# A change to a kernel

A Trainium2 kernel in raw Bass. Each change is traced through the code before it is run; then its result is given, and at the end why.

## The inputs

From the reference program:

~~~python
kernel_name = 'mk_gnn_resnorm_d4_gnn_r32_6cab62'
~~~

The reference program's inputs, by name, type and shape:

~~~text
x: float32 [3125, 16]
src: int32 [103125]
dst: int32 [103125]
edge_attr_16: float32 [103125, 16]
edge_type_8: int32 [103125]
edge_type_90: int32 [103125]
edge_weight: float32 [103125]
L0_gnn_weight: float32 [16]
L0_gnn_self_loop_weight: float32 []
L1_gnn_W_l: float32 [16, 16]
L1_gnn_b_l: float32 [16]
L1_gnn_W_r: float32 [16, 16]
L2_gnn_edge_emb: float32 [8, 256]
L2_gnn_w_ih: float32 [48, 16]
L2_gnn_w_hh: float32 [48, 16]
L2_gnn_b_ih: float32 [48]
L2_gnn_b_hh: float32 [48]
L3_gnn_Ws: float32 [16, 16]
L3_gnn_Wa: float32 [1, 48]
L3_gnn_weight: float32 [30, 16, 16]
L3_gnn_w_comp: float32 [90, 30]
~~~

## The kernel

This version passes the check below. Parts that the changes do not touch are left out, as marked.

~~~python
import concourse.bass as bass
from concourse import mybir
from contextlib import ExitStack
NODES, EDGES, D = 3125, 103125, 16
P = 128
HI = -(-NODES // P)
GROUPS = 5
BLOCKS = HI // GROUPS
SPAN = BLOCKS * P
PADDED = HI * P
TILES = -(-EDGES // P)
T = 13
FULL = EDGES // (P * T) * T
TAIL = EDGES - FULL * P
BATCHES = TILES // T
TURNS = BATCHES // 2
TYPES, RELS, BASES = 8, 90, 30
PARTS = 3
ROW3 = D + 1
CUT = 30
COLS = [PARTS * D + 1, PARTS * D, PARTS * D, PARTS * 2 * D]
STRIDE = [256, 256, 256, 512]
BANKS = [3, 3, 3, 5]
STAGES = 8
EPS = 1e-5
BY_DMA = [5, 5, 7, 7]
PICKS = [T - n for n in BY_DMA]
PICKED = max(PICKS)
TYPED = max(PICKS[2:])
BY_ACT = [12, 10, T, T]
PICK_BANKS = [2, 2, 1, 1]
PICK_STEP = [128, 128, 80, 80]
CODES = [1, 1, 2, 2]
GD = GROUPS * D
STEP2 = -(-NODES * 2 * P * T // EDGES)
STEP1 = STEP2 // 2
MARGIN = (P - STEP1) // 2
SPREAD = MARGIN + PADDED + 1
class Steps:
    def __init__(self, sem):
        self.sem, self.base, self.at, self.turn = sem, 0, 0, None
    def mark(self, ins):
        ins.then_inc(self.sem, 1)
        self.at += 1
    def value(self):
        return self.base + self.at + (0 if self.turn is None else self.turn)
def gnn_kernel(nc, a, tables, out):
    fp32, bf16, fp16, i32 = mybir.dt.float32, mybir.dt.bfloat16, mybir.dt.float16, mybir.dt.int32
    ALU, ACT, AX = mybir.AluOpType, mybir.ActivationFunctionType, mybir.AxisListType
    assert BATCHES * T == TILES and TURNS * 2 == BATCHES and BLOCKS * GROUPS == HI
    with ExitStack() as ctx:
        def sb(name, shape, dt=fp32):
            return ctx.enter_context(nc.sbuf_tensor(name, shape, dt))
        def sem(name):
            return ctx.enter_context(nc.semaphore(name))
        rows = [sb(f"row_number{k}", [P, TILES]) for k in range(3)]
        code = sb("code", [P, TILES])
# ... lines 58 to 67 left out
        own_codes = sb("own_codes", [P, 2, T])
# ... lines 69 to 86 left out
        at = (PICKED + 2 * TYPED) * P
        type_lookup = moving[:, 1, at:at + 2 * TYPED * P].rearrange("p (q e) -> p q e", q=2)
        at += 2 * TYPED * P
        distance = moving[:, 1, at:at + T * P]
        gates = moving[:, 0, 0:2 * HI * 4 * D].bitcast(fp32).rearrange("p (h c) -> p h c", h=HI)
        type_f = [moving[:].rearrange("p q c -> p (q c)")[:, 2 * k * TILES:2 * (k + 1) * TILES].bitcast(fp32) for k in range(2)]
        source_x = sb("source_x", [P, TYPED, D])
        source_tmp = sb("source_tmp", [P, TYPED, D])
        type_raw = [sb("emb_rows", [TYPES, D * D]), sb("wrel_by_rel", [RELS, D * D])]
        type_rest = sb("type_rest", [RELS, D * D])
        type_parts = [sb("emb_parts", [TYPES, PARTS, D * D], bf16), sb("wrel_parts", [RELS, PARTS, D * D], bf16)]
        spread = sb("spread", [P, SPREAD])
        xparts = sb("xparts", [P, BLOCKS, PARTS, GD], bf16)
        fold = sb("fold", [COLS[0], D + 1])
        block_code = sb("block_code", [P, GROUPS])
        bounds = sb("bounds", [P, 2])
        ones = sb("ones", [P, 1])
# ... lines 104 to 140 left out
        wrel_rows = sb("wrel_rows", [RELS, D * D])
        wrel = sb("wrel", [D, RELS, ROW3])
# ... lines 143 to 148 left out
        sums = ctx.enter_context(nc.psum_tensor("sums", [P, 5 * 512], fp32))
        nodes = ctx.enter_context(nc.psum_tensor("nodes", [P, 3, 512], fp32))
        cleared = sem("cleared")
        loaded = {n: sem(f"loaded_{n}") for n in ("dst", "src", "w", "types", "attr", "weights")}
# ... lines 153 to 174 left out
        wrel_out = sem("wrel_out")
        wrel_saved = sem("wrel_saved")
        wrel_loaded = sem("wrel_loaded")
# ... lines 178 to 196 left out
        by_rel_loaded = sem("by_rel_loaded")
# ... lines 198 to 209 left out
        def sums_of(layer):
            return sums[:, 0:BLOCKS * STRIDE[layer]].rearrange("p (j c) -> p j c", j=BLOCKS)
        def by_group(t):
            return t.rearrange("p (a j) d -> p j a d", j=BLOCKS)
        def part_of(layer, lo):
            c = COLS[layer]
            return sums_of(layer)[:, :, 0:GROUPS * c].rearrange("p j (a c) -> p j a c", a=GROUPS)[:, :, :, lo:lo + D]
        x = cat[:, :, 0:D]
        XPOSE = -(-HI // 4)
        GATES = -(-HI // 8)
# ... lines 220 to 225 left out
        def picked_rows(layer, q):
            at, n, step = 512 * PICK_BANKS[layer] * q, PICKS[layer], PICK_STEP[layer]
            return sums[:, at:at + n * step].rearrange("p (t c) -> p t c", t=n)[:, :, 0:GD]
        matrices = sums[:, 1024:1024 + TYPED * D * D]
        def lookup_of(layer):
            return lookup if layer < 2 else lookup_typed
        def windows_of(layer):
            return near_onehot if layer < 2 else near_onehot32
        def near_width(layer):
            return (COLS[0], COLS[1], D, 2 * D)[layer]
        def message32(layer, q):
            d = near_width(layer)
            return parts[:, q, 0:2 * T * d].bitcast(fp32).rearrange("p (t d) -> p t d", t=T)
        def window_sums(q, c):
            return nodes[0:c, q, 0:P]
        def folded(h, d):
            at = 512 * (h // T) + d * (h % T) if d == 2 * D else d * h
            return sums[:, at:at + d]
        def bank(name):
            return nodes[:, fill_no[name] % 3, :]
        def four(g):
            return range(4 * g, min(4 * g + 4, HI))
        block = ctx.enter_context(nc.Block())
        @block.sync
        def _(sp):
            def load_edges(tile, name, s, width=1):
                sp.dma_start(tile[:, 0:FULL * width], a[name]).then_inc(s, 16)
                whole = TAIL // T
                sp.dma_start(tile[0:whole, FULL * width:TILES * width],
                             a[name + "_tail"][0:whole * T * width].rearrange("(p t) -> p t", p=whole)).then_inc(s, 16)
                sp.dma_start(tile[whole:whole + 1, FULL * width:(FULL + TAIL - whole * T) * width],
                             a[name + "_tail"][whole * T * width:TAIL * width].rearrange("(p t) -> p t", p=1)).then_inc(s, 16)
# ... lines 258 to 264 left out
            w = [(l0_w[:], a["L0_gnn_weight"].partition_broadcast(P)),
                 (l0_self[:], a["L0_gnn_self_loop_weight"].partition_broadcast(P)),
                 (l1_w[0:D, :], a["W_rT"]), (l1_w[D:2 * D, :], a["W_lT"]),
                 (l1_b[:], a["L1_gnn_b_l"].partition_broadcast(P)),
                 (emb[:], a["L2_gnn_edge_embT"]),
                 (gate_w[0:D, 0:2 * D], a["w_hhT"][:, 0:2 * D]), (gate_w[0:D, 3 * D:4 * D], a["w_hhT"][:, 2 * D:3 * D]),
                 (gate_w[D:2 * D, 0:3 * D], a["w_ihT"]),
                 (b_ih[:], a["L2_gnn_b_ih"].partition_broadcast(P)), (b_hh[:], a["L2_gnn_b_hh"].partition_broadcast(P)),
                 (type_raw[0][:], a["L2_gnn_edge_emb"]),
                 (ws[:], a["L3_gnn_Ws"]), (waT[:], a["WaT"]), (compT[:], a["w_compT"]), (bases[:], a["bases"])]
            for dst, src in w:
                sp.dma_start(dst, src).then_inc(loaded["weights"], 16)
            load_edges(edge_i["type8"], "edge_type_8", loaded["types"])
            load_edges(edge_i["type90"], "edge_type_90", loaded["types"])
            load_edges(attr[:].rearrange("p t d -> p (t d)"), "edge_attr_16", loaded["attr"], D)
            sp.wait_ge(wrel_out, 1)
            sp.dma_start(tables["wrel"].rearrange("(i r o) -> r i o", i=D, r=RELS),
                         wrel_rows[:].rearrange("r (i o) -> r i o", i=D)).then_inc(wrel_saved, 16)
            sp.wait_ge(wrel_saved, 16)
            sp.dma_start(wrel[:, :, 0:D], tables["wrel"].rearrange("(r i o) -> i r o", r=RELS, i=D)).then_inc(wrel_loaded, 16)
            sp.dma_start(type_raw[1][:], tables["wrel"].rearrange("(r c) -> r c", r=RELS)).then_inc(by_rel_loaded, 16)
            whole = TILES // P
            for k in range(3):
                sp.wait_ge(codesT_part, 2 * (k + 1))
                codes = tables["codes"][k * TILES * P:(k + 1) * TILES * P].rearrange("(t p) -> t p", p=P)
                sp.dma_start(codes[0:whole * P, :].rearrange("(c t) p -> t c p", t=P), codesT[:, k, 0:whole, :]).then_inc(codesT_saved, 16)
                sp.dma_start(codes[whole * P:TILES, :], codesT[0:TILES - whole * P, k, whole, :]).then_inc(codesT_saved, 16)
# ... lines 292 to 295 left out
            def send_codes(layer):
                n = PICKS[layer] * P
                def send(b, q):
                    at = b * (T * P) + BY_DMA[layer] * P
                    sp.dma_start(code_all[:, q, 0:n], tables["codes"][bass.ds(at, n)].partition_broadcast(P)).then_inc(code_all_ready[q], 16)
                    if CODES[layer] == 2:
                        at = at + (layer - 1) * TILES * P
                        sp.dma_start(type_all[:, q, 0:n], tables["codes"][bass.ds(at, n)].partition_broadcast(P)).then_inc(code_all_ready[q], 16)
                if layer:
                    sp.wait_ge(lookup_ready, layer * BATCHES)
                send(0, 0)
                send(1, 1)
                with sp.Fori(0, TURNS - 1) as i:
                    for q in range(2):
                        sp.wait_ge(lookup_ready, i * 2 + (layer * BATCHES + q + 1))
                        send(i * 2 + 2 + q, q)
            with sp.If_eq(is_far, 0):
                send_codes(0)
            sp.wait_ge(cat_ready, 1)
            sp.dma_start(tables["rows1"].rearrange("(h p) d -> p h d", p=P), x).then_inc(table1_saved, 16)
            with sp.If_eq(is_far, 0):
                send_codes(1)
            sp.wait_ge(wrel_ready, 1)
            sp.dma_start(tables["wrel_split"].rearrange("i (k c) -> i k c", k=PARTS), wrel_split).then_inc(wrel_parked, 16)
            sp.wait_ge(wrel_parked, 16)
            sp.wait_ge(table_staged, 1)
            sp.dma_start(tables["rows2"].rearrange("(h p t) d -> p h (t d)", p=P, t=TYPES), table2).then_inc(table2_saved, 16)
            with sp.If_eq(is_far, 0):
                send_codes(2)
            sp.wait_ge(cat_ready, 4)
            split = tables["wrel_split"].rearrange("i (k c) -> i k c", k=PARTS)
            for k in range(PARTS):
                for part in range(2):
                    at = (part * PARTS + k) * D
                    sp.dma_start(w_parts12[at:at + D, :], split[:, part, :]).then_inc(wrel_stacked, 16)
                sp.dma_start(w_part3[k * D:(k + 1) * D, :], split[:, 2, :]).then_inc(wrel_stacked, 16)
            rows3 = tables["rows3"].rearrange("(h p r) d -> h p (r d)", p=P, r=RELS)
# ... lines 333 to 343 left out
        def _(pool):
            nc.gpsimd.iota(count_i[:], pattern=[[1, BLOCKS * P]], base=0, channel_multiplier=0).then_inc(iota_done, 1)
            nc.gpsimd.iota(diff[:], pattern=[[1, P]], base=0, channel_multiplier=-1,
                           allow_small_or_imprecise_dtypes=True).then_inc(iota_done, 1)
            nc.gpsimd.iota(starts, pattern=[[STEP2, TURNS], [STEP1, 2], [0, T]], base=-MARGIN,
                           channel_multiplier=0).then_inc(starts_done, 1)
            pool.wait_ge(far_ready, 1)
            is_far = pool.alloc_register("is_far_pool")
            pool.reg_load(is_far, far[0:1, 0:1])
            def gather(layer, tiles, near):
                table = (a["x"], tables["rows1"], tables["rows2"], tables["rows3"])[layer]
                width = ROW3 if layer == 3 else D
# ... lines 356 to 378 left out
        def _(act):
            def evacuate(name, dst, src, done, value):
                act.wait_ge(filled, fill_no[name] + 1)
                nc.scalar.copy(dst, src).then_inc(done, 1)
                act.wait_ge(done, value)
                act.sem_inc(emptied[fill_no[name] % 3], 1)
            def transpose_out(step, rows, base):
                for g in range(XPOSE):
                    n = 128 * len(four(g))
                    evacuate(f"{step}_xpose{g}", catT[0:rows, 512 * g:512 * g + n],
                             bank(f"{step}_xpose{g}")[0:rows, 0:n], catT_ready, base + g + 1)
            near = Steps(near_act_step)
            def near_feed(layer):
                numbers = rows[max(0, layer - 1)]
                def fill(b, q):
                    near.mark(nc.scalar.copy(row_ring[:, q, :], numbers[:, bass.ds(b * T, T)]))
                    near.mark(nc.scalar.copy(code_ring[:, q, :], code[:, bass.ds(b * T, T)]))
                    act.wait_ge(near.sem, near.value())
                    act.sem_inc(ring_ready, 1)
                def windows(b, q):
                    act.wait_ge(added, b + (layer * BATCHES + 1))
                    n = BY_ACT[layer]
                    for t in range(n):
                        last = nc.scalar.activation(distance[:, t * P:(t + 1) * P], count[:, 0:P], ACT.Abs,
                                                    bias=code_ring[:, q, t:t + 1], scale=-1.0)
                    near.mark(last)
                    act.wait_ge(near.sem, near.value())
                    nc.scalar.activation(windows_of(layer)[:, q, 0:n, :].rearrange("p t c -> p (t c)"), distance[:, 0:n * P], ACT.Relu,
                                         bias=1.0, scale=-1.0).then_inc(windows_ready, 1)
# ... lines 408 to 421 left out
            def feed(layer):
                with act.If_eq(is_far, 0):
                    near_feed(layer)
                with act.Else():
                    far_feed(layer)
            def far_feed(layer):
                numbers = rows[max(0, layer - 1)]
                with act.Fori(0, TURNS) as i:
                    for q in range(2):
                        act.wait_ge(taken, i * 2 + (layer * BATCHES + q + 1))
                        nc.scalar.copy(row_ring[:, q, :], numbers[:, bass.ds(i * (2 * T) + q * T, T)]).then_inc(act_step, 1)
                        nc.scalar.copy(code_ring[:, q, :], code[:, bass.ds(i * (2 * T) + q * T, T)]).then_inc(act_step, 1)
                        act.wait_ge(act_step, i * 4 + (layer * 2 * BATCHES + 2 * q + 2))
                        act.sem_inc(ring_ready, 1)
            def root(k):
                act.wait_ge(var_ready, k)
                nc.scalar.activation(var[:], var[:], ACT.Sqrt, bias=eps[:], scale=1.0 / D).then_inc(std_ready, 1)
            evacuate("wrel", wrel_rows[:], bank("wrel")[0:RELS, 0:D * D], wrel_out, 1)
            def codes_out(k):
                last, n = TILES % P, -(-TILES // P) - 5
                evacuate(f"codes{k}_0", codesT[:, k, 0:4, :].rearrange("t c p -> t (c p)"), bank(f"codes{k}_0"), codesT_part, 2 * k + 1)
                b = bank(f"codes{k}_1")
                act.wait_ge(filled, fill_no[f"codes{k}_1"] + 1)
                nc.scalar.copy(codesT[:, k, 4:4 + n, :].rearrange("t c p -> t (c p)"), b[:, 0:n * P])
                nc.scalar.copy(codesT[0:last, k, 4 + n, :], b[0:last, n * P:(n + 1) * P]).then_inc(codesT_part, 1)
                act.wait_ge(codesT_part, 2 * k + 2)
                act.sem_inc(emptied[fill_no[f"codes{k}_1"] % 3], 1)
# ... lines 449 to 489 left out
        def _(dve):
            step = Steps(dve_step)
            def link(ins):
                step.mark(ins)
                dve.wait_ge(step.sem, step.value())
            V = nc.vector
            for n in ("src", "type8", "type90"):
# ... lines 497 to 515 left out
            link(V.tensor_copy(fold[:, D:D + 1], ident[0:COLS[0], COLS[0] - 1:COLS[0]]))
            dve.wait_ge(loaded["dst"], 48)
            link(V.tensor_copy(dst_f, edge_i["dst"]))
            dve.wait_ge(starts_done, 1)
# ... lines 520 to 525 left out
            def split_by_span(f, group, rest):
                link(V.tensor_scalar(group, f, float(SPAN), None, ALU.is_ge))
                for k in range(2, GROUPS):
                    link(V.scalar_tensor_tensor(group, f, float(SPAN * k), group, ALU.is_ge, ALU.add))
                link(V.scalar_tensor_tensor(rest, group, -float(SPAN), f, ALU.mult, ALU.add))
            dve.wait_ge(loaded["src"], 48)
            link(V.tensor_copy(rows[0][:], edge_i["src"]))
            split_by_span(rows[0][:], src_a, src_code)
            dve.sem_inc(edges_ready[2], 1)
            split_by_span(dst_f, dst_a, code[:])
            def empty(name, ins_of):
                dve.wait_ge(filled, fill_no[name] + 1)
                link(ins_of(bank(name)))
                dve.sem_inc(emptied[fill_no[name] % 3], 1)
# ... lines 540 to 552 left out
            dve.sem_inc(edges_ready[0], 1)
            dve.wait_ge(loaded["types"], 96)
            V.scalar_tensor_tensor(rows[1][:], rows[0][:], float(TYPES), edge_i["type8"], ALU.mult, ALU.add)
            link(V.scalar_tensor_tensor(rows[2][:], rows[0][:], float(RELS), edge_i["type90"], ALU.mult, ALU.add))
            dve.sem_inc(edges_ready[1], 1)
            V.tensor_copy(type_f[0], edge_i["type8"])
            link(V.tensor_copy(type_f[1], edge_i["type90"]))
            dve.sem_inc(types_ready, 1)
            dve.wait_ge(loaded["weights"], 16 * 16)
            link(V.tensor_copy(wa_wide[:], waT[:].unsqueeze(2).to_broadcast([D, 3, P])))
            dve.sem_inc(wide_ready, 1)
            V.tensor_tensor(gate_b[:, 0:2 * D], b_ih[:, 0:2 * D], b_hh[:, 0:2 * D], ALU.add)
            V.tensor_copy(gate_b[:, 2 * D:3 * D], b_ih[:, 2 * D:3 * D])
            link(V.tensor_copy(gate_b[:, 3 * D:4 * D], b_hh[:, 2 * D:3 * D]))
            empty("score_w", lambda b: V.tensor_copy(score_w[:], b[0:D, 0:1]))
            empty("score_wide", lambda b: V.tensor_copy(score_wide[:].rearrange("p k d -> p (k d)"), b[:, 0:3 * D]))
            dve.wait_ge(by_rel_loaded, 16)
            for k, n in enumerate((TYPES, RELS)):
                raw = type_raw[k][:] if k == 0 else type_raw[k][:].rearrange("r (i o) -> r o i", i=D)
                left = type_rest[0:n, :]
                if k == 1:
                    left = left.rearrange("r (o i) -> r o i", i=D)
                part = [type_parts[k][:, m, :] if k == 0 else type_parts[k][:, m, :].rearrange("r (o i) -> r o i", i=D)
                        for m in range(PARTS)]
                link(V.tensor_copy(part[0], raw))
                link(V.tensor_tensor(left, raw, part[0], ALU.subtract))
                link(V.tensor_copy(part[1], left))
                link(V.tensor_tensor(part[2], left, part[1], ALU.subtract))
            dve.wait_ge(filled, fill_no["codes2_1"] + 1)
            dve.wait_ge(loaded["attr"], 48)
            dve.wait_ge(loaded["w"], 48)
            dve.wait_ge(x_loaded, 32)
            dve.sem_inc(taken, 2)
            dve.sem_inc(picked_taken, 2)
            dve.sem_inc(matrices_taken, 1)
            dve.sem_inc(window_taken, 2)
            def tiles_of(b, lo=0, hi=T):
                return bass.ds(b * T + lo, hi - lo)
            def own_score_product(b):
                return V.tensor_tensor(attr_tmp[:], attr[:, tiles_of(b), :],
                                       score_wide[:, 1, :].unsqueeze(1).to_broadcast([P, T, D]), ALU.mult)
            def own_score_sum(b):
                return V.tensor_reduce(attr_score[:, tiles_of(b)], attr_tmp[:], AX.X, ALU.add)
            def cut_message(layer, b, q, wait_rows, step, between, done):
                gap = [0]
                def link(ins):
                    step.mark(ins)
                    value = step.value()
                    between(gap[0])
                    gap[0] += 1
                    dve.wait_ge(step.sem, value)
                c, d = COLS[layer], 2 * D if layer == 3 else D
                par = parts[:, q, 0:T * c].rearrange("p (t c) -> p t c", t=T)
# ... lines 606 to 628 left out
            def count_column():
                for q in range(2):
                    V.memset(parts[:, q, 0:T * COLS[0]].rearrange("p (t c) -> p t c", t=T)[:, :, COLS[0] - 1], 1.0)
            def loop_of(step, turns, body):
                step.base, step.at = step.base + step.at, 0
                kind, layer = body.layer_kind
                probe = marks_of[body.layer_kind] + (2 if kind == "near" and BY_ACT[layer] < T else 0)
                with dve.Fori(0, turns) as i:
                    step.turn = i * probe
                    body(i)
                assert step.at == probe, (body.layer_kind, step.at)
                step.base, step.at, step.turn = step.base + turns * probe, 0, None
            def far_scatter(layer):
                c = COLS[layer]
                def turn(i):
                    for q in range(2):
                        b = i * 2 + q
                        now = b + (layer * BATCHES + 1)
                        dve.wait_ge(ring_ready, now)
                        dve.wait_ge(added, now)
                        for t in range(T):
                            V.tensor_scalar(onehot[:, q, t, :], count[:], code_ring[:, q, t:t + 1], None, ALU.is_equal)
                        par = cut_message(layer, b, q,
                                          lambda: dve.wait_ge(gathered[layer][q], i * (16 * T) + 16 * T), away,
                                          lambda n: None, None)
                        V.tensor_tensor(moving[:, q, 0:T * GROUPS * c].rearrange("p (t a c) -> p t a c", t=T, a=GROUPS),
                                        par.unsqueeze(2).to_broadcast([P, T, GROUPS, c]),
                                        in_group[:, tiles_of(b), :].unsqueeze(3).to_broadcast([P, T, GROUPS, c]),
                                        ALU.mult).then_inc(moving_ready, 1)
                if layer == 0:
                    count_column()
                turn.layer_kind = ("far", layer)
                loop_of(away, TURNS, turn)
                dve.wait_ge(sums_ready, layer + 1)
                step_ = away
                d = 2 * D if layer == 3 else D
                def link(ins):
                    step_.mark(ins)
                    dve.wait_ge(step_.sem, step_.value())
                for dst, lo in ((agg, 0), (agg2, D))[:2 if layer == 3 else 1]:
                    link(V.tensor_copy(by_group(dst[:]), part_of(layer, lo)))
                    for k in range(1, PARTS):
                        link(V.tensor_tensor(by_group(dst[:]), by_group(dst[:]), part_of(layer, lo + k * d), ALU.add))
                if layer == 0:
                    counts = sums_of(0)[:, :, 0:GROUPS * COLS[0]].rearrange("p j (a c) -> p j a c", a=GROUPS)[:, :, :, COLS[0] - 1]
                    link(V.tensor_copy(inv_count[:].rearrange("p (a j) -> p j a", j=BLOCKS), counts))
                dve.sem_inc(sums_taken, 1)
            def near_scatter(layer):
                c, by_dma, n = near_width(layer), BY_DMA[layer], PICKS[layer]
                per_load = 16 * CODES[layer]
                loads = sum(16 * k * TURNS for k in CODES[:layer])
                types = (TYPES, RELS)[layer - 2]
                lookups = BLOCKS + CODES[layer] - 1
                by_act = BY_ACT[layer]
                source, source_t = source_x[:, 0:min(n, TYPED), :], source_tmp[:, 0:min(n, TYPED), :]
                prod = product[:, 0:n * D * D] if layer >= 2 else None
                mats = matrices[:, 0:n * D * D] if layer >= 2 else None
                gaps = {0: 6, 1: 5, 2: 6, 3: 5}[layer]
                def link(ins):
                    near.mark(ins)
                    dve.wait_ge(near.sem, near.value())
                def look_up(b, q, turn, lo=0, hi=lookups):
                    if lo == 0 and hi:
                        dve.wait_ge(code_all_ready[q], turn * per_load + (loads + per_load))
                    for k in range(lo, hi):
                        if k < BLOCKS:
                            last = V.tensor_scalar(lookup_of(layer)[:, q, k, 0:n * P], code_all[:, q, 0:n * P],
                                                   block_code[:, k:k + 1], None, ALU.is_equal)
                        else:
                            last = V.tensor_scalar(type_lookup[0:types, q, 0:n * P], type_all[0:types, q, 0:n * P],
                                                   block_code[0:types, 0:1], None, ALU.is_equal)
                        if k == lookups - 1:
                            last.then_inc(lookup_ready, 1)
                def send(b, q, turn, following):
                    def some(k):
                        for t in range(by_act + k * (T - by_act) // gaps, by_act + (k + 1) * (T - by_act) // gaps):
                            V.tensor_scalar(near_onehot[:, q, t, :], count[:, 0:P], own_codes[:, q, t:t + 1], None, ALU.is_equal)
                        if following:
                            look_up(b + 2, q, turn + 1, -(-k * lookups // gaps), -(-(k + 1) * lookups // gaps))
                    def link(ins, k):
                        near.mark(ins)
                        value = near.value()
                        if k is not None:
                            some(k)
                        dve.wait_ge(near.sem, value)
                    now = b + (layer * BATCHES + 1)
                    if by_act < T:
                        link(V.tensor_copy(own_codes[:, q, by_act:T], code[:, tiles_of(b, by_act)]), None)
                    dve.wait_ge(picked, now)
                    mask = masked[:, 0:n * GD]
                    V.tensor_tensor(mask.rearrange("p (t a d) -> p t a d", t=n, a=GROUPS),
                                    picked_rows(layer, q).rearrange("p t (a d) -> p t a d", a=GROUPS),
                                    in_group[:, tiles_of(b, by_dma), :].unsqueeze(3).to_broadcast([P, n, GROUPS, D]),
                                    ALU.mult).then_inc(picked_taken, 1)
                    some(0)
                    dve.wait_ge(picked_taken, now + 2)
                    row = gathered_rows[:, q, by_dma:T, 0:D] if layer < 2 else source
                    link(V.tensor_reduce(row, mask.rearrange("p (t a d) -> p t d a", t=n, a=GROUPS), AX.X, ALU.add), 1)
                    used = 2
                    if layer >= 2:
                        if layer == 3:
                            near.mark(V.tensor_tensor(source_t, source,
                                                      score_wide[:, 0, :].unsqueeze(1).to_broadcast([P, n, D]), ALU.mult))
                        dve.wait_ge(matrices_ready, b + ((layer - 2) * BATCHES + 1))
                        V.tensor_tensor(prod.rearrange("p (t o i) -> p t o i", t=n, o=D),
                                        mats.rearrange("p (t o i) -> p t o i", t=n, o=D),
                                        source.unsqueeze(2).to_broadcast([P, n, D, D]), ALU.mult).then_inc(matrices_taken, 1)
                        some(2)
                        dve.wait_ge(matrices_taken, b + ((layer - 2) * BATCHES + 2))
                        if layer == 3:
                            near.mark(V.tensor_reduce(gathered_rows[:, q, by_dma:T, D], source_t, AX.X, ALU.add))
                        msg = message32(layer, q)
                        link(V.tensor_reduce(msg[:, by_dma:T, 0:D],
                                             prod.rearrange("p (t o i) -> p t o i", t=n, o=D), AX.X, ALU.add), 3)
                        if layer == 2:
                            link(own_score_product(b), 4)
                            near.mark(own_score_sum(b))
                        dve.wait_ge(gathered[layer][q], turn * (16 * by_dma) + 16 * by_dma)
                        if layer == 3:
                            near.mark(V.tensor_tensor(score[:], gathered_rows[:, q, :, D], attr_score[:, tiles_of(b)], ALU.add))
                        link(V.tensor_copy(msg[:, 0:by_dma, 0:D], gathered_rows[:, q, 0:by_dma, 0:D]), gaps - 1)
                        dve.sem_inc(taken, 1)
                        if layer == 2:
                            dve.sem_inc(moving_ready, 1)
                        else:
                            V.tensor_tensor(msg[:, :, D:2 * D], msg[:, :, 0:D], score[:].unsqueeze(2).to_broadcast([P, T, D]),
                                            ALU.mult).then_inc(moving_ready, 1)
                        return
                    cut_message(layer, b, q, lambda: dve.wait_ge(gathered[layer][q], turn * (16 * by_dma) + 16 * by_dma), near,
                                lambda k: some(used + k), moving_ready)
                def add_window(b, q, turn):
                    dve.wait_ge(added, b + (layer * BATCHES + 3))
                    at = bass.ds(turn * STEP2 + q * STEP1, P)
                    V.tensor_tensor(spread[0:c, at], spread[0:c, at], window_sums(q, c), ALU.add).then_inc(window_taken, 1)
# ... lines 763 to 776 left out
                def turn(i):
                    for q in range(2):
                        add_window(i * 2 + q, q, i)
                        send(i * 2 + 2 + q, q, i + 1, True)
# ... lines 781 to 805 left out
            def scatter(layer):
                with dve.If_eq(is_far, 0):
                    near_scatter(layer)
                with dve.Else():
                    far_scatter(layer)
            def wide(t, n=D):
                return t.unsqueeze(1).to_broadcast([P, HI, n])
            def each(t):
                return t.unsqueeze(2).to_broadcast([P, HI, D])
            def norm(layer, ready):
                link(V.tensor_reduce(mean[:], y[:], AX.X, ALU.add))
                link(V.tensor_scalar(mean[:], mean[:], 1.0 / D, None, ALU.mult))
                link(V.tensor_tensor(y[:], y[:], each(mean[:]), ALU.subtract))
                link(V.tensor_tensor(square[:], y[:], y[:], ALU.mult))
                V.tensor_reduce(var[:], square[:], AX.X, ALU.add).then_inc(var_ready, 1)
                dve.wait_ge(std_ready, layer + 1)
                link(V.reciprocal(mean[:], var[:]))
                link(V.tensor_tensor(x, y[:], each(mean[:]), ALU.mult))
                if ready:
                    dve.sem_inc(cat_ready, 1)
# ... lines 826 to 832 left out
            link(V.tensor_tensor(y[:], agg[:], x, ALU.add))
            norm(0, 1)
            scatter(1)
            link(V.tensor_tensor(cat[:, :, D:2 * D], agg[:], each(inv_count[:]), ALU.mult))
            dve.sem_inc(cat_ready, 1)
            link(V.tensor_tensor(agg[:], x, wide(l1_b[:]), ALU.add))
            empty("l1_linear", lambda b: V.tensor_tensor(y[:].rearrange("p h d -> p (h d)"), b[:, 0:HI * D],
                                                         agg[:].rearrange("p h d -> p (h d)"), ALU.add))
            norm(1, 3)
            dve.wait_ge(wrel_loaded, 16)
            link(V.tensor_copy(wrel[:, :, D:ROW3], score_w[:].unsqueeze(1).to_broadcast([D, RELS, 1])))
            whole = wrel[:].rearrange("i r o -> i (r o)")
            link(V.tensor_copy(wrel_split[:, 0, :], whole))
            link(V.tensor_tensor(whole, whole, wrel_split[:, 0, :], ALU.subtract))
# ... lines 847 to 897 left out
        def _(pe):
            def start(name):
                n = fill_no[name]
                if n >= 3:
                    pe.wait_ge(emptied[n % 3], n // 3)
                return bank(name)
            def transpose(step, rows):
                for g in range(XPOSE):
                    b = start(f"{step}_xpose{g}")
                    for k, h in enumerate(four(g)):
                        last = nc.tensor.transpose(b[0:rows, k * P:(k + 1) * P], cat[:, h, 0:rows], ident[:])
                    last.then_inc(filled, 1)
            def far_scatter(layer):
                c = COLS[layer]
                for b in range(BANKS[layer]):
                    nc.tensor.matmul(sums[:, 512 * b:512 * b + 512], zeros[:, 0:P], zeros[:], start=True, stop=False)
                with pe.Fori(0, TURNS) as i:
                    for q in range(2):
                        pe.wait_ge(moving_ready, i * 2 + (layer * BATCHES + q + 1))
                        mov = moving[:, q, 0:T * GROUPS * c].rearrange("p (t c) -> p t c", t=T)
                        for t in range(T):
                            for j in range(BLOCKS):
                                last = nc.tensor.matmul(sums_of(layer)[:, j, 0:GROUPS * c], onehot[:, q, t, j * P:(j + 1) * P],
                                                        mov[:, t, :], start=False, stop=False, skip_group_check=True)
                        last.then_inc(added, 1)
                for b in range(BANKS[layer]):
                    last = nc.tensor.matmul(sums[:, 512 * b:512 * b + 512], zeros[:, 0:P], zeros[:], start=False, stop=True)
                last.then_inc(sums_ready, 1)
            def near_scatter(layer):
                c, n = near_width(layer), PICKS[layer]
                def pick(b, q):
                    pe.wait_ge(lookup_ready, b + (layer * BATCHES + 1))
                    pe.wait_ge(picked_taken, b + (layer * BATCHES + 1))
                    for t in range(n):
                        for j in range(BLOCKS):
                            for k in range(PARTS):
                                last = nc.tensor.matmul(picked_rows(layer, q)[:, t, :], lookup_of(layer)[:, q, j, t * P:(t + 1) * P], xparts[:, j, k, :],
                                                        start=j == 0 and k == 0, stop=j == BLOCKS - 1 and k == PARTS - 1)
                    last.then_inc(picked, 1)
                def pick_matrices(b, q):
                    if layer < 2:
                        return
                    types = (TYPES, RELS)[layer - 2]
                    pe.wait_ge(matrices_taken, b + ((layer - 2) * BATCHES + 1))
                    for t in range(n):
                        for k in range(PARTS):
                            last = nc.tensor.matmul(matrices[:, t * D * D:(t + 1) * D * D], type_lookup[0:types, q, t * P:(t + 1) * P],
                                                    type_parts[layer - 2][:, k, :], start=k == 0, stop=k == PARTS - 1)
                    last.then_inc(matrices_ready, 1)
                def add(b, q):
                    pe.wait_ge(windows_ready, b + (layer * BATCHES + 1))
                    pe.wait_ge(window_taken, b + (layer * BATCHES + 1))
                    pe.wait_ge(moving_ready, b + (layer * BATCHES + 1))
                    for t in range(T):
                        msg = parts[:, q, t * c:(t + 1) * c] if layer < 2 else message32(layer, q)[:, t, :]
                        last = nc.tensor.matmul(window_sums(q, c), msg, windows_of(layer)[:, q, t, :],
                                                start=t == 0, stop=t == T - 1)
                    last.then_inc(added, 1)
# ... lines 956 to 975 left out
            def scatter(layer):
                if layer:
                    pe.wait_ge(sums_taken, layer)
                with pe.If_eq(is_far, 0):
                    near_scatter(layer)
                with pe.Else():
                    far_scatter(layer)
            pe.wait_ge(const_done, 1)
            pe.sem_inc(added, 2)
            pe.wait_ge(loaded["weights"], 16 * 16)
            nc.tensor.matmul(start("wrel")[0:RELS, 0:D * D], compT[:], bases[:].rearrange("b i o -> b (i o)"),
                             start=True, stop=True).then_inc(filled, 1)
            pe.wait_ge(bounds_ready, 1)
            nc.tensor.matmul(start("bounds")[0:1, 0:1], bounds[:, 1:2], ones[:], start=True, stop=True).then_inc(filled, 1)
            def codes(k, numbers):
                for g in range(2):
                    b = start(f"codes{k}_{g}")
                    for m, t in enumerate(range(4 * g * P, min(4 * (g + 1) * P, TILES), P)):
                        n = min(P, TILES - t)
                        last = nc.tensor.transpose(b[0:n, m * P:(m + 1) * P], numbers[:, t:t + n], ident[:])
                    last.then_inc(filled, 1)
            pe.wait_ge(edges_ready[2], 1)
            codes(0, src_code)
            nc.tensor.matmul(start("score_w")[0:D, 0:1], ws[:], waT[:, 0:1], start=True, stop=True).then_inc(filled, 1)
            b = start("score_wide")
            pe.wait_ge(wide_ready, 1)
# ... lines 1002 to 1045 left out
            pe.wait_ge(catT_ready, 4 * XPOSE)
            pe.wait_ge(wrel_stacked, 16 * 3 * PARTS)
            for h in range(HI):
                for c in range(3):
# ... lines 1050 to 1053 left out
                    nc.tensor.matmul(b[:, 0:CUT * ROW3], x_splitT[0:PARTS * D, h * P:(h + 1) * P], w_part3[:, cols],
                                     start=False, stop=True).then_inc(filled, 1)
            scatter(3)
def kernel(**inputs):
# ... lines 1058 to 1063 left out
    def give(name, x):
        x = _np.ascontiguousarray(x)
        arrays[f"in_{name}"] = x
        given[name] = nc.dram_tensor(f"in_{name}", x.shape, _mybir.dt.from_np(x.dtype), kind="ExternalInput").ap()
# ... lines 1068 to 1085 left out
    tables = {
        "wrel": nc.dram_tensor("wrel_flat", (RELS * D * D,), f32).ap(),
        "codes": nc.dram_tensor("edge_codes", (3 * TILES * P,), _mybir.dt.float16).ap(),
        "wrel_split": nc.dram_tensor("wrel_split_bf16", (D, PARTS * RELS * ROW3), _mybir.dt.bfloat16).ap(),
        "rows1": nc.dram_tensor("rows1", (PADDED, D), f32).ap(),
        "rows2": nc.dram_tensor("rows2", (PADDED * TYPES, D), f32).ap(),
        "rows3": nc.dram_tensor("rows3", (PADDED * RELS, ROW3), f32).ap(),
    }
    out = nc.dram_tensor("out_0", (NODES, D), f32, kind="ExternalOutput").ap()
# ... lines 1095 to 1098 left out
~~~

## The check

Each version is built for the chip and then run in the instruction-level simulator with its race detector on. The run must end, and the outputs must be finite and agree with the reference within bounds. A version can fail by a data race, a semaphore race, a deadlock, NaN or inf, wrong values, a read of memory that it has not written, or a refusal by the build. The simulator fills memory that was never written with NaN and refuses most reads of bytes that still belong to an earlier tile.

## Change 1, to the kernel above

~~~diff
--- before.py
+++ after.py
@@ -92,9 +92,12 @@
         type_f = [moving[:].rearrange("p q c -> p (q c)")[:, 2 * k * TILES:2 * (k + 1) * TILES].bitcast(fp32) for k in range(2)]
         source_x = sb("source_x", [P, TYPED, D])
         source_tmp = sb("source_tmp", [P, TYPED, D])
-        type_raw = [sb("emb_rows", [TYPES, D * D]), sb("wrel_by_rel", [RELS, D * D])]
+        type_raw = [sb("emb_rows", [PARTS * TYPES, D * D]), sb("wrel_by_rel", [RELS, D * D])]
         type_rest = sb("type_rest", [RELS, D * D])
-        type_parts = [sb("emb_parts", [TYPES, PARTS, D * D], bf16), sb("wrel_parts", [RELS, PARTS, D * D], bf16)]
+        type_parts = [sb("emb_parts", [PARTS * TYPES, PARTS, D * D], bf16), sb("wrel_parts", [RELS, PARTS, D * D], bf16)]
+        emb_stack = sb("emb_stack", [PARTS * TYPES, D * D], bf16)
+        type_code = sb("type_code", [P, 1])
+        own_part = sb("own_part", [P, PARTS])
         spread = sb("spread", [P, SPREAD])
         xparts = sb("xparts", [P, BLOCKS, PARTS, GD], bf16)
         fold = sb("fold", [COLS[0], D + 1])
@@ -270,19 +273,13 @@
                  (gate_w[0:D, 0:2 * D], a["w_hhT"][:, 0:2 * D]), (gate_w[0:D, 3 * D:4 * D], a["w_hhT"][:, 2 * D:3 * D]),
                  (gate_w[D:2 * D, 0:3 * D], a["w_ihT"]),
                  (b_ih[:], a["L2_gnn_b_ih"].partition_broadcast(P)), (b_hh[:], a["L2_gnn_b_hh"].partition_broadcast(P)),
-                 (type_raw[0][:], a["L2_gnn_edge_emb"]),
+                 *[(type_raw[0][k * TYPES:(k + 1) * TYPES, :], a["L2_gnn_edge_emb"]) for k in range(PARTS)],
                  (ws[:], a["L3_gnn_Ws"]), (waT[:], a["WaT"]), (compT[:], a["w_compT"]), (bases[:], a["bases"])]
             for dst, src in w:
                 sp.dma_start(dst, src).then_inc(loaded["weights"], 16)
             load_edges(edge_i["type8"], "edge_type_8", loaded["types"])
             load_edges(edge_i["type90"], "edge_type_90", loaded["types"])
             load_edges(attr[:].rearrange("p t d -> p (t d)"), "edge_attr_16", loaded["attr"], D)
-            sp.wait_ge(wrel_out, 1)
-            sp.dma_start(tables["wrel"].rearrange("(i r o) -> r i o", i=D, r=RELS),
-                         wrel_rows[:].rearrange("r (i o) -> r i o", i=D)).then_inc(wrel_saved, 16)
-            sp.wait_ge(wrel_saved, 16)
-            sp.dma_start(wrel[:, :, 0:D], tables["wrel"].rearrange("(r i o) -> i r o", r=RELS, i=D)).then_inc(wrel_loaded, 16)
-            sp.dma_start(type_raw[1][:], tables["wrel"].rearrange("(r c) -> r c", r=RELS)).then_inc(by_rel_loaded, 16)
             whole = TILES // P
             for k in range(3):
                 sp.wait_ge(codesT_part, 2 * (k + 1))
@@ -311,6 +308,12 @@
                         send(i * 2 + 2 + q, q)
             with sp.If_eq(is_far, 0):
                 send_codes(0)
+            sp.wait_ge(wrel_out, 1)
+            sp.dma_start(tables["wrel"].rearrange("(i r o) -> r i o", i=D, r=RELS),
+                         wrel_rows[:].rearrange("r (i o) -> r i o", i=D)).then_inc(wrel_saved, 16)
+            sp.wait_ge(wrel_saved, 16)
+            sp.dma_start(wrel[:, :, 0:D], tables["wrel"].rearrange("(r i o) -> i r o", r=RELS, i=D)).then_inc(wrel_loaded, 16)
+            sp.dma_start(type_raw[1][:], tables["wrel"].rearrange("(r c) -> r c", r=RELS)).then_inc(by_rel_loaded, 16)
             sp.wait_ge(cat_ready, 1)
             sp.dma_start(tables["rows1"].rearrange("(h p) d -> p h d", p=P), x).then_inc(table1_saved, 16)
             with sp.If_eq(is_far, 0):
@@ -558,7 +561,14 @@
             V.tensor_copy(type_f[0], edge_i["type8"])
             link(V.tensor_copy(type_f[1], edge_i["type90"]))
             dve.sem_inc(types_ready, 1)
-            dve.wait_ge(loaded["weights"], 16 * 16)
+            part_no = own_part[:, 0:1]
+            link(V.tensor_scalar(own_part[:, 1:2], block_code[:, 0:1], float(TYPES), None, ALU.is_ge))
+            link(V.tensor_scalar(own_part[:, 2:3], block_code[:, 0:1], float(2 * TYPES), None, ALU.is_ge))
+            link(V.tensor_tensor(part_no, own_part[:, 1:2], own_part[:, 2:3], ALU.add))
+            V.scalar_tensor_tensor(type_code[:], part_no, -float(TYPES), block_code[:, 0:1], ALU.mult, ALU.add)
+            link(V.tensor_tensor(own_part[:, 1:2], own_part[:, 1:2], own_part[:, 2:3], ALU.subtract))
+            link(V.tensor_scalar(part_no, part_no, 0.0, None, ALU.is_equal))
+            dve.wait_ge(loaded["weights"], 16 * 18)
             link(V.tensor_copy(wa_wide[:], waT[:].unsqueeze(2).to_broadcast([D, 3, P])))
             dve.sem_inc(wide_ready, 1)
             V.tensor_tensor(gate_b[:, 0:2 * D], b_ih[:, 0:2 * D], b_hh[:, 0:2 * D], ALU.add)
@@ -566,18 +576,6 @@
             link(V.tensor_copy(gate_b[:, 3 * D:4 * D], b_hh[:, 2 * D:3 * D]))
             empty("score_w", lambda b: V.tensor_copy(score_w[:], b[0:D, 0:1]))
             empty("score_wide", lambda b: V.tensor_copy(score_wide[:].rearrange("p k d -> p (k d)"), b[:, 0:3 * D]))
-            dve.wait_ge(by_rel_loaded, 16)
-            for k, n in enumerate((TYPES, RELS)):
-                raw = type_raw[k][:] if k == 0 else type_raw[k][:].rearrange("r (i o) -> r o i", i=D)
-                left = type_rest[0:n, :]
-                if k == 1:
-                    left = left.rearrange("r (o i) -> r o i", i=D)
-                part = [type_parts[k][:, m, :] if k == 0 else type_parts[k][:, m, :].rearrange("r (o i) -> r o i", i=D)
-                        for m in range(PARTS)]
-                link(V.tensor_copy(part[0], raw))
-                link(V.tensor_tensor(left, raw, part[0], ALU.subtract))
-                link(V.tensor_copy(part[1], left))
-                link(V.tensor_tensor(part[2], left, part[1], ALU.subtract))
             dve.wait_ge(filled, fill_no["codes2_1"] + 1)
             dve.wait_ge(loaded["attr"], 48)
             dve.wait_ge(loaded["w"], 48)
@@ -677,7 +675,7 @@
                 c, by_dma, n = near_width(layer), BY_DMA[layer], PICKS[layer]
                 per_load = 16 * CODES[layer]
                 loads = sum(16 * k * TURNS for k in CODES[:layer])
-                types = (TYPES, RELS)[layer - 2]
+                types = (PARTS * TYPES, RELS)[layer - 2]
                 lookups = BLOCKS + CODES[layer] - 1
                 by_act = BY_ACT[layer]
                 source, source_t = source_x[:, 0:min(n, TYPED), :], source_tmp[:, 0:min(n, TYPED), :]
@@ -696,7 +694,7 @@
                                                    block_code[:, k:k + 1], None, ALU.is_equal)
                         else:
                             last = V.tensor_scalar(type_lookup[0:types, q, 0:n * P], type_all[0:types, q, 0:n * P],
-                                                   block_code[0:types, 0:1], None, ALU.is_equal)
+                                                   (type_code if layer == 2 else block_code)[0:types, 0:1], None, ALU.is_equal)
                         if k == lookups - 1:
                             last.then_inc(lookup_ready, 1)
                 def send(b, q, turn, following):
@@ -708,18 +706,20 @@
                     def link(ins, k):
                         near.mark(ins)
                         value = near.value()
-                        if k is not None:
-                            some(k)
+                        some(k)
                         dve.wait_ge(near.sem, value)
                     now = b + (layer * BATCHES + 1)
                     if by_act < T:
-                        link(V.tensor_copy(own_codes[:, q, by_act:T], code[:, tiles_of(b, by_act)]), None)
+                        near.mark(V.tensor_copy(own_codes[:, q, by_act:T], code[:, tiles_of(b, by_act)]))
+                    copied = near.value()
                     dve.wait_ge(picked, now)
                     mask = masked[:, 0:n * GD]
                     V.tensor_tensor(mask.rearrange("p (t a d) -> p t a d", t=n, a=GROUPS),
                                     picked_rows(layer, q).rearrange("p t (a d) -> p t a d", a=GROUPS),
                                     in_group[:, tiles_of(b, by_dma), :].unsqueeze(3).to_broadcast([P, n, GROUPS, D]),
                                     ALU.mult).then_inc(picked_taken, 1)
+                    if by_act < T:
+                        dve.wait_ge(near.sem, copied)
                     some(0)
                     dve.wait_ge(picked_taken, now + 2)
                     row = gathered_rows[:, q, by_dma:T, 0:D] if layer < 2 else source
@@ -836,6 +836,23 @@
             link(V.tensor_tensor(cat[:, :, D:2 * D], agg[:], each(inv_count[:]), ALU.mult))
             dve.sem_inc(cat_ready, 1)
             link(V.tensor_tensor(agg[:], x, wide(l1_b[:]), ALU.add))
+            dve.wait_ge(by_rel_loaded, 16)
+            for k, n in enumerate((PARTS * TYPES, RELS)):
+                raw = type_raw[k][:] if k == 0 else type_raw[k][:].rearrange("r (i o) -> r o i", i=D)
+                left = type_rest[0:n, :]
+                if k == 1:
+                    left = left.rearrange("r (o i) -> r o i", i=D)
+                part = [type_parts[k][:, m, :] if k == 0 else type_parts[k][:, m, :].rearrange("r (o i) -> r o i", i=D)
+                        for m in range(PARTS)]
+                link(V.tensor_copy(part[0], raw))
+                link(V.tensor_tensor(left, raw, part[0], ALU.subtract))
+                link(V.tensor_copy(part[1], left))
+                link(V.tensor_tensor(part[2], left, part[1], ALU.subtract))
+            link(V.tensor_scalar(type_rest[0:PARTS * TYPES, :], type_parts[0][:, 0, :], own_part[0:PARTS * TYPES, 0:1], None, ALU.mult))
+            for m in range(1, PARTS):
+                to = type_rest[0:PARTS * TYPES, :] if m < PARTS - 1 else emb_stack[:]
+                link(V.scalar_tensor_tensor(to, type_parts[0][:, m, :], own_part[0:PARTS * TYPES, m:m + 1],
+                                            type_rest[0:PARTS * TYPES, :], ALU.mult, ALU.add))
             empty("l1_linear", lambda b: V.tensor_tensor(y[:].rearrange("p h d -> p (h d)"), b[:, 0:HI * D],
                                                          agg[:].rearrange("p h d -> p (h d)"), ALU.add))
             norm(1, 3)
@@ -937,12 +954,16 @@
                 def pick_matrices(b, q):
                     if layer < 2:
                         return
-                    types = (TYPES, RELS)[layer - 2]
                     pe.wait_ge(matrices_taken, b + ((layer - 2) * BATCHES + 1))
                     for t in range(n):
+                        if layer == 2:
+                            last = nc.tensor.matmul(matrices[:, t * D * D:(t + 1) * D * D],
+                                                    type_lookup[0:PARTS * TYPES, q, t * P:(t + 1) * P], emb_stack[:],
+                                                    start=True, stop=True)
+                            continue
                         for k in range(PARTS):
-                            last = nc.tensor.matmul(matrices[:, t * D * D:(t + 1) * D * D], type_lookup[0:types, q, t * P:(t + 1) * P],
-                                                    type_parts[layer - 2][:, k, :], start=k == 0, stop=k == PARTS - 1)
+                            last = nc.tensor.matmul(matrices[:, t * D * D:(t + 1) * D * D], type_lookup[0:RELS, q, t * P:(t + 1) * P],
+                                                    type_parts[1][:, k, :], start=k == 0, stop=k == PARTS - 1)
                     last.then_inc(matrices_ready, 1)
                 def add(b, q):
                     pe.wait_ge(windows_ready, b + (layer * BATCHES + 1))
~~~

### Trace

1. The diff, hunk by hunk.
- Buffers: `emb_rows` and `emb_parts` grow from 8 to 24 partitions. `emb_stack` [24, 256] bf16, `type_code` [P, 1] and `own_part` [P, 3] are new.
- Weight list: the single `type_raw[0]` load becomes three, to partitions 0-7, 8-15 and 16-23, on `loaded["weights"]`.
- SP: the five statements on `wrel_out`, `wrel_saved`, `wrel_loaded` and `by_rel_loaded` move behind `send_codes(0)`.
- DVE setup: `own_part` and `type_code` are computed, and the weights wait becomes `16 * 18`.
- DVE: the part-splitting block moves behind the layer 1 bias add, with the `emb_stack` fold added.
- `near_scatter`: `types` is 24 in layer 2, compared with `type_code`.
- `send`: the `own_codes` copy is marked, and its wait moves behind the mask product.
- PE: layer 2 `pick_matrices` becomes one matmul per t over 24 rows.

2. Buffers. Per partition the growth is 512 B for `emb_stack`, 4 B for `type_code` and 12 B for `own_part`. The taller tensors keep their row length. The growth is small.

3. Weight loads, counted. The entries are `l0_w`, `l0_self` (2), the `l1_w` halves (4), `l1_b` (5), `emb` (6), three `gate_w` pieces (9), `b_ih`, `b_hh` (11), then `type_raw[0]` once (12), and `ws`, `waT`, `compT`, `bases` (16). This agrees with the old 16 * 16 = 256. With three loads of `type_raw[0]` the count is 18, so the final value is 288. Each of these DMAs goes out with `.then_inc(loaded["weights"], 16)` and no wait between them. The order now puts `ws`, `waT`, `compT`, `bases` at positions 15 to 18.

4. Who waits on this semaphore? DVE waits for `16 * 18` = 288, the whole. On PE the printed code has `pe.wait_ge(const_done, 1)`, `pe.sem_inc(added, 2)`, `pe.wait_ge(loaded["weights"], 16 * 16)`, and then the matmul `compT[:], bases[:].rearrange("b i o -> b (i o)")`. No hunk of the diff touches that line, so PE still waits for 256 of 288.

5. Can 256 be reached with `compT` or `bases` not landed? If the DMAs ended strictly in issue order, 256 would be reached after the sixteenth, `waT`, with `compT` (17) and `bases` (18) still outstanding. If they end out of order, any mix of increments adding to 256 opens the wait. The Trainium skill, on DMA, says completion is not FIFO per issuing engine, and that two DMAs in flight on one semaphore can let a wait pass early. Does something earlier on PE order it? `const_done` concerns constants, and the only other printed statement there is an increment by PE itself. Nothing printed closes this: the wait can be met by different sets of increments, and the matmul behind it reads the two last loads.

6. Later PE readers of the same set. The `score_w` matmul reads `ws` and `waT` after `edges_ready[2]`, a signal that DVE gives before its own 288 wait, so that does not cover it either. `score_wide` waits on `wide_ready`, which DVE raises after 288; that one is covered.

7. The moved SP block. Does anything before `send_codes(0)` finishes need `wrel_loaded` or `by_rel_loaded`? DVE's `by_rel_loaded` wait moves behind scatter(1), and its `wrel_loaded` wait is behind `norm(1, 3)`. `send_codes(0)` needs `lookup_ready` from DVE's layer 0, which no longer has `by_rel_loaded` in front. SP then meets `wrel_out` from ACT's first evacuation, whose PE fill is the first. No cycle is seen. The DRAM write and the two reads of `tables["wrel"]` still have `wrel_saved` between them.

8. DVE setup values. For p = 3, 10, 20: column 1 is 0, 1, 1; column 2 is 0, 0, 1; `part_no` is 0, 1, 2. `type_code` = p - 8 * part_no gives 3, 2, 4. Column 1 minus column 2 gives 0, 1, 0, and `part_no == 0` gives 1, 0, 0. So columns 0, 1, 2 are the selectors of parts 0, 1, 2. Does overwriting `part_no` disturb `type_code`? The `type_code` op is issued before a linked op whose wait stands before the overwrite, and DVE's queue is strict FIFO by the Trainium skill's PSUM page. `block_code` is written in lines that are left out.

9. The fold. m = 0 writes `type_rest[0:24]` in fp32, m = 1 adds in place, and m = 2 writes `emb_stack` in bf16. Exactly one selector is 1 per row, so each row holds one bf16 part and nothing rounds. Rows 0-7 hold part 0, 8-15 part 1, 16-23 part 2. Each step is linked. The raw rows 8-23 come from the duplicated loads, behind DVE's 288 wait.

10. Layer 2 lookup and matmul. `type_all` is broadcast to P partitions, so rows 0-23 exist. For type 4 the rows 4, 12 and 20 match, and one matmul with start and stop both true sums the three parts. That equals the earlier three-matmul sum up to the order of fp32 addition. `emb_stack` is complete before DVE's layer 2 lookups raise `lookup_ready`, which `pick` waits for; the call order of `pick` and `pick_matrices` lies in the left-out part of near_scatter.

11. `send` with `by_act` 12 or 10. The copy into `own_codes` is marked once, as before, so `loop_of`'s probe count is unchanged. `copied` is taken directly after that mark, and `dve.wait_ge(near.sem, copied)` stands before `some(0)`, ahead of every read of `own_codes` in that `send`. The deferred wait closes. For layers 2 and 3, `by_act` is 13: no copy and no wait, and the remaining calls pass an integer k.

12. Weighing. The layout arithmetic, the moved blocks and the deferred wait hold. What fails is PE's stale 256 against a total of 288 made by eighteen unordered DMAs. That wait is ambiguous on every schedule, since no order makes a fixed set of sixteen meet it. The resulting unordered reads of `compT` and `bases` come one instruction later, at the matmul behind the wait. The forecast is that the semaphore race at PE's weights wait is reported first, with a data race on `bases` or `compT` as the second possibility.

Verdict before the run: it fails with a semaphore race (chance of passing: 4 in 100).

### Result

The version failed with a semaphore race.

~~~text
SemaphoreRace: PE (I-4234) waits for semaphore $106 loaded_weights >= 256, which can be met by SP (I-64) (incremented it to 16), SP (I-65) (incremented it to 32), SP (I-66) (incremented it to 48), SP (I-67) (incremented it to 64), SP (I-68) (incremented it to 80), SP (I-69) (incremented it to 96), SP (I-70) (incremented it to 112), SP (I-71) (incremented it to 128), SP (I-72) (incremented it to 144), SP (I-73) (incremented it to 160), SP (I-74) (incremented it to 176), SP (I-75) (incremented it to 192), SP (I-76) (incremented it to 208), SP (I-77) (incremented it to 224), SP (I-78) (incremented it to 240), SP (I-79) (incremented it to 256) and also by SP (I-66) (incremented it to 48), SP (I-67) (incremented it to 64), SP (I-68) (incremented it to 80), SP (I-69) (incremented it to 96), SP (I-70) (incremented it to 112), SP (I-71) (incremented it to 128), SP (I-72) (incremented it to 144),
~~~

## Trying a fix

Steps 4, 5 and 12 found this fault: PE (I-4234) waits for loaded_weights >= 256 while SP's unordered loads, I-64 onward, can meet it by different sets; the message is cut inside the second set. The total is now 18 * 16 = 288, so PE's wait has to count all eighteen.

~~~diff
--- before.py
+++ after.py
@@ -1004,5 +1004,5 @@
             pe.wait_ge(const_done, 1)
             pe.sem_inc(added, 2)
-            pe.wait_ge(loaded["weights"], 16 * 16)
+            pe.wait_ge(loaded["weights"], 16 * 18)
             nc.tensor.matmul(start("wrel")[0:RELS, 0:D * D], compT[:], bases[:].rearrange("b i o -> b (i o)"),
                              start=True, stop=True).then_inc(filled, 1)
~~~

With 288 on PE only the full set of eighteen increments meets the wait, so the race closes, and the score_w matmul behind it on PE is covered too. SP issues all eighteen loads without waiting on PE, so no deadlock arises. The remaining risk is a fault that the first one hid: the shifted block on SP, the order of pick and pick_matrices, or a left-out reader. These look sound in the printed lines, so passing is likely. Chance of passing: 82 in 100.

The patched version passed the check.

The run confirms that 288 on PE closes the race; the patched version was not run on a chip. The patch cures the fault: PE's matmuls now wait for all eighteen loads, as before the change they waited for all sixteen. It makes PE wait also for loads that its matmuls do not read, as the old full count did; with one shared semaphore and unordered loads, only the full count shows that the needed ones have landed. It gives up no part of the change. The printed code shows no other place to mend, since DVE already waits for `16 * 18`.

## Why change 1 failed

The deciding rule, for equal increments by DMAs as here: a wait for at least a count is safe against an increment it did not count only if that increment is ordered after the wait or after the increments it counted. The rule is how the check judges such waits. The Trainium skill's DMA page supports the danger behind it with a case observed on trn2, where increments of a later DMA on a shared semaphore let a wait pass before the earlier DMA had fully landed. Before the change the wait asked for the whole total, so no load was left uncounted. A chip would be exposed too, since PE could read weights that have not landed; not run.

The trace in hindsight. The forecast was right. Step 5 decided it, on the counts of steps 3 and 4, and these hold.

The patched version differs from the failing one only in PE's wait, so the moved SP block, the `own_part` selectors, the `emb_stack` fold and the deferred `own_codes` wait passed together with it in the simulator, as far as the run takes those branches; none was tested alone. Step 6's exposed `score_w` read stands behind the same PE wait and goes with it. Steps 8 and 10 left the writing of `block_code` and the order of `pick` and `pick_matrices` to lines left out; the pass brought no fault there to light.

To carry over. When a change adds DMAs to a group that shares one semaphore, recount the total and check the wait on every engine that uses that semaphore, not only the one the change edits.
